# A change to a kernel

A Trainium2 kernel in raw Bass. Each change is traced through the code before it is run; then its result is given, and at the end why.

## The inputs

From the reference program:

~~~python
kernel_name = 'mk_flamingo_gated_d4_seqx_r8_d970b9'
~~~

The reference program's inputs, by name, type and shape:

~~~text
x: float32 [4, 256, 256]
ctx_512: float32 [4, 256, 64]
g_xattn: float32 [4]
g_ffn: float32 [4]
L0_xattn_Wq: float32 [64, 64]
L0_xattn_Wk: float32 [64, 64]
L0_xattn_gamma_raw: float32 []
L0_ffn_gate_w: float32 [16, 256]
L0_ffn_w13: float32 [16, 352, 256]
L0_ffn_w2: float32 [16, 256, 176]
L0_ffn_sw13: float32 [704, 256]
L0_ffn_sw2: float32 [256, 352]
L1_xattn_Wq: float32 [2048, 256]
L1_xattn_w_kc_q: float32 [16, 128, 192]
L1_xattn_w_kc_kv: float32 [16, 128, 64]
L1_xattn_W_qr: float32 [16, 192, 64]
L1_xattn_W_kr: float32 [16, 64, 64]
L1_xattn_Wo: float32 [256, 2048]
L1_ffn_w1: float32 [704, 256]
L1_ffn_w2: float32 [704, 256]
L1_ffn_w3: float32 [256, 704]
L2_xattn_Wc: float32 [256, 256]
L2_xattn_bc: float32 [256]
L2_ffn_W_base: float32 [256, 256]
L2_ffn_b_base: float32 [256]
L2_ffn_W_router: float32 [8, 256]
L2_ffn_A_w: float32 [8, 8, 256]
L2_ffn_B_w: float32 [8, 256, 8]
L3_xattn_Wq: float32 [256, 256]
L3_xattn_Wkv_expand: float32 [512, 64]
L3_xattn_Wout: float32 [256, 256]
L3_ffn_Wr: float32 [256, 8]
L3_ffn_br: float32 [8]
L3_ffn_Wd: float32 [8, 256, 16]
L3_ffn_bd: float32 [8, 16]
L3_ffn_Wu: float32 [8, 16, 256]
L3_ffn_bu: float32 [8, 256]
~~~

## The kernel

This version passes the check below. Parts that the changes do not touch are left out, as marked.

~~~python
from contextlib import ExitStack
import concourse.bass as bass
from concourse import mybir
F32 = mybir.dt.float32
BF16 = mybir.dt.bfloat16
ACT = mybir.ActivationFunctionType
ALU = mybir.AluOpType
AX = mybir.AxisListType.X
P = 128
NB = 4
S = 256
D = 256
TILES = NB * S // P
NH = 16
DC = 64
# ... lines 16 to 28 left out
ROUNDS = 2 * NB
PAIRS = NH // 2
ITEMS = ROUNDS * PAIRS
# ... lines 32 to 40 left out
def causal(n):
    return n >= NB
def job(n):
    return ("lora", n - 1) if n <= NB else ("adapter", n - 1 - NB)
def normalised():
    order = []
    for b in range(NB):
        order += [("graph", b), ("moe", b)]
    order += [("latent", b) for b in range(NB)] + [("ternary", b) for b in range(NB)] + [("late", 0)]
    for n in range(ROUNDS + 1):
        if n + 1 < ROUNDS:
            order.append(("late", n + 1))
        if n:
            order.append(("job", n))
    return order
NORMALISED = normalised()
def after_moe(b):
    return NORMALISED.index(("moe", b + 1) if b + 1 < NB else ("latent", 0))
# ... lines 59 to 62 left out
def latent_fills():
    order = [(6, "kr", 0, 0), (4, "q", 0, 0), (5, "q", 0, 1), (0, "s", 0, 0), (4, "q", 0, 2), (5, "q", 0, 3),
             (2, "s", 0, 1), (7, "turn", 0, 0), (6, "kr", 1, 0)]
    order += [(4 + i % 2, "q", 0, i) for i in range(4, PAIRS1)]
    for n in range(ITEMS1 + 2):
        if n < ITEMS1:
            order.append((4, "t", n // PAIRS1, n % PAIRS1))
        if 1 <= n <= ITEMS1:
            order.append((6, "o", (n - 1) // PAIRS1, (n - 1) % PAIRS1))
        if n + 2 < ITEMS1:
            order.append((2 * (n % 2), "s", (n + 2) // PAIRS1, (n + 2) % PAIRS1))
        if n % PAIRS1 == TURN1_AT and n // PAIRS1 + 1 < NB:
            order.append((6, "turn", n // PAIRS1 + 1, 0))
        if n + Q_AHEAD < ITEMS1:
            order.append((6, "q", (n + Q_AHEAD) // PAIRS1, n % PAIRS1))
        if n >= 2 and (n - 2) % PAIRS1 == 0:
            order.append((7, "y", (n - 2) // PAIRS1, 0))
    return order
def heads_of(p):
    c, jj, e = p // 4, p // 2 % 2, p % 2
    return c, e, (2 * jj, 2 * jj + 1)
def late_fills():
# ... lines 85 to 120 stand in the diff
    order = [("fold", 0, k) for k in range(3)] + [("graph", 0, 0), ("fold", 0, 3), ("turn", -1, 0)]
    for b in range(NB):
        order += [("router", b, 0), ("combine", b, 0)]
        if b + 1 < NB:
            order += [("fold", b + 1, k) for k in range(4)] + [("graph", b + 1, 0)]
        else:
            order.append(("abs", 0, 0))
        order.append(("turn", b, 0))
    return [("moe",) + key for key in order]
def all_fills():
    banks = {k: ["start"] for k in range(8)}
    banks[7] += moe_fills()
    for phase in PHASES:
        if phase in ("latent", "late"):
            for bank, what, b, k in latent_fills() if phase == "latent" else late_fills():
                banks[bank].append((phase, what, b, k))
# ... lines 137 to 141 left out
def fills_before(phase, bank):
    for n, key in enumerate(BANK_FILLS[bank]):
        if key[0] in PHASES[PHASES.index(phase):]:
# ... lines 145 to 148 left out
def fill_at(phase, what, b, k=0):
    for bank, keys in BANK_FILLS.items():
        if (phase, what, b, k) in keys:
            return bank, keys.index((phase, what, b, k)) + 1
    raise KeyError((phase, what, b, k))
def build(nc, a, out):
    with ExitStack() as ctx:
# ... lines 156 to 159 left out
        PS = ctx.enter_context(nc.psum_tensor("PS", [P, 8, 512], F32))
# ... lines 161 to 173 left out
        TG = sb("TG", [P, 9])
# ... lines 175 to 219 left out
        for slot in range(2):
            cut = areas(arena, slot * 4352)
            fold_w.append([cut(P, 4, D), cut(96, 2, 4, P), cut(DC, 4, 192), cut(DC, 4, DC),
                           cut(P, 4, DC), cut(P, 4, D)])
        W_d_flat = W_d[:, :, :].rearrange("p a b -> p (a b)")
        cut = areas(arena, 0)
        qT1 = cut(P, 2 * PAIRS1, S)
        PR, PT = cut(P, 2, 1024), cut(P, 2, 1024)
        OT1 = cut(P, 2, S)
        NM1, DEN1 = cut(P, 2, 4), cut(P, 2, 4)
        cut = areas(arena, CH1 * S)
        PL, PLT = cut(P, 2, 1024), cut(P, 2, 1024)
        OTR, XJ = cut(P, 2, S), cut(P, 2, S)
# ... lines 233 to 238 left out
        cut = areas(mlp_w, 0)
# ... lines 240 to 250 left out
        cut = areas(W_d_flat, 0)
# ... lines 252 to 254 left out
        cut = areas(W_g[:, :, :].rearrange("p a b -> p (a b)"), 0)
# ... lines 256 to 261 left out
        bc_2, biasb_2 = cut(P, D), cut(P, D)
        cut = areas(W_u[:, :, :].rearrange("p a b -> p (a b)"), 0)
# ... lines 264 to 274 left out
        cut = areas(mlp_w, 0)
# ... lines 276 to 288 left out
        filled = [sem(f"bank_filled{k}") for k in range(8)]
        drained = [sem(f"bank_drained{k}") for k in range(8)]
# ... lines 291 to 310 left out
        mv_ready, rstd_ready, xn_ready = sem("mv_ready"), sem("rstd_ready"), sem("xn_ready")
# ... lines 312 to 325 left out
        def next_no(phase, b):
            return NORMALISED.index((phase, 0)) + b + 1
        N_FIRST = 3
        @block.sync
        def _(sp):
# ... lines 331 to 368 left out
            for dst, name in ((half_rows, "half_rows"), (KG, "keys_2"), (VG, "values_2"), (wo_2, "wo_2"),
                              (bc_2, "bc_2"), (wb_2, "wb_2"), (ra_2, "ra_2"), (bt_2, "bt_2"),
                              (biasb_2, "biasb_2"), (wq_3, "wq_3"), (wk_3, "wk_3"), (wv_3, "wv_3"),
# ... lines 372 to 375 left out
            for b in range(NB):
                bank, value = fill_at("late", "job_y", NB + 1 + b)
# ... lines 378 to 382 left out
        def _(pool):
            def rstd(n, first=False):
                pool.wait_ge(mv_ready, n + 1)
                if not first:
                    pool.wait_ge(xn_ready, n)
# ... lines 388 to 431 left out
            for n in range(NORMALISED.index(("late", 1)), len(NORMALISED)):
                rstd(n)
        @block.scalar
        def _(act):
# ... lines 436 to 445 left out
            act.activation(TG[:, 0:8], gates[:, 0:8], ACT.Tanh)
            act.activation(TG[:, 8:9], gates[:, 8:9], ACT.Tanh, scale=0.5).then_inc(gates_ready, 1)
# ... lines 448 to 453 left out
            def evacuate(phase, what, b, k, *copies):
                bank, value = fill_at(phase, what, b, k)
                act.wait_ge(filled[bank], value)
                for dst, src in copies:
                    last = act.activation(dst, src, ACT.Copy)
                last.then_inc(drained[bank], 1)
            def fold_out(n, k):
# ... lines 461 to 464 left out
                evacuate("moe", "fold", n, k, (dst, src))
# ... lines 466 to 472 left out
            xt_out(fill_at("moe", "turn", -1)[1], 0)
            for b in range(NB):
# ... lines 475 to 480 left out
                for c in range(PAIRS0):
# ... lines 482 to 493 left out
                    if c == 1:
                        evacuate("moe", "combine", b, 0, (CT[p][:, :], PS[:, 7, 0:P].bitcast(BF16)))
# ... lines 496 to 500 left out
                    if c == TURN_AT:
                        xt_out(fill_at("moe", "turn", b)[1], 1 - p)
            def keys_out(j):
                bank, _ = fill_at("latent", "kr", j)
                evacuate("latent", "kr", j, 0, (KR[:, 2 * j * S:(2 * j + 2) * S], PS[:, bank, :]))
            def query_out(m):
                b, i = m // PAIRS1, m % PAIRS1
                bank, _ = fill_at("latent", "q", b, i)
                evacuate("latent", "q", b, i, (qT1[:, m % (2 * PAIRS1), :], PS[:, bank, 0:S]))
            def latent_turned(b):
                bank, value = fill_at("latent", "turn", b)
# ... lines 512 to 525 left out
            def turned_out(n):
# ... lines 527 to 529 left out
                evacuate("latent", "t", n // PAIRS1, n % PAIRS1,
                         (PT[:, n % 2, :].rearrange("p (e s) -> p e s", e=2), PS[:, 4:6, :]))
            def outputs_out(n):
                evacuate("latent", "o", n // PAIRS1, n % PAIRS1, (OT1[:, n % 2, :], PS[:, 6, 0:S]))
# ... lines 534 to 571 left out
            def late_queries(r):
                what = "q" if causal(r) else "turn"
                bank, value = fill_at("late", what, r)
                act.wait_ge(filled[bank], value)
                masked_out(r, PS[:, bank, :].rearrange("p (c s) -> p c s", c=2)).then_inc(drained[bank], 1)
            def late_values(r):
                bank, value = fill_at("late", "v", r)
                act.wait_ge(filled[bank], value)
                act.wait_ge(pads_set, 2)
                rows = PS[:, bank, :].rearrange("p (n e d) -> p n e d", e=2, d=16)
                slots = VC[r % 2].rearrange("p t f -> p (t f)").rearrange("p (n w) -> p n w", w=64)
                for e in range(2):
                    last = act.activation(slots[:, :, 48 * e:48 * e + 16], rows[:, :, e, :], ACT.Copy)
                last.then_inc(drained[bank], 1)
            def late_exponents(n):
# ... lines 587 to 593 stand in the diff
                    for i in range(2):
                        k, w = 2 * x + i, P if causal(r) and i == 0 else S
                        h = i * NH + 2 * p + x
                        last = act.activation(PL[:, n % 2, k * S:k * S + w], PS[:, bank + x, i * S:i * S + w],
                                              ACT.Exp, bias=NML[:, n % 2, k:k + 1],
                                              accum_out=DENL[:, r % 2, h:h + 1])
                last.then_inc(drained[bank], 1)
# ... lines 601 to 608 stand in the diff
                    last = act.activation(EX[:, i, 0:E3], LG[:, i, 0:E3], ACT.Exp, bias=NMAX[:, i:i + 1],
                                          accum_out=Z[:, i:i + 1])
                last.then_inc(exp_ready, 1)
            def job_mixed(r):
                if job(r)[0] == "lora":
                    evacuate("late", "job_mixed", r, 0, (HWT[:, :], PS[:, 7, 0:S]))
                else:
                    evacuate("late", "job_mixed", r, 0, (HWT[:, :], PS[:, 7, 0:S]),
                             (WT[0:E3, :], PS[0:E3, 7, S:2 * S]))
            def job_turned(r):
                evacuate("late", "job_turn", r, 0, (XJ, PS[:, 7, :].rearrange("p (c s) -> p c s", c=2)))
            act.wait_ge(drained[7], fills_before("late", 7))
            act.wait_ge(late_loaded, LATE)
            masked_out(0, XT[0][:, :, :]).then_inc(queries_ready, 1)
            late_exponents(0)
            late_exponents(1)
# ... lines 625 to 656 stand in the diff
        @block.vector
        def _(dve):
            done = [0, 0]
            parts = [0]
            def part():
# ... lines 662 to 664 left out
            def start(at_):
                done[0], done[1] = at_, 0
# ... lines 667 to 680 left out
            def stats(b):
                link(dve.bn_stats(BN[:, 0, :], X[:, b * 2, :]))
                link(dve.bn_stats(BN[:, 1, :], X[:, b * 2 + 1, :]))
                part()
                dve.bn_aggr(MV[:, 0, :], BN[:, 0, :])
                dve.bn_aggr(MV[:, 1, :], BN[:, 1, :]).then_inc(mv_ready, 1)
            def normalise(n, b, used, bank=7):
                dve.wait_ge(rstd_ready, n + 1)
                if used is not None:
                    dve.wait_ge(filled[bank], used)
                for i in range(2):
                    last = dve.tensor_scalar(XN[:, i, :], X[:, b * 2 + i, :], MV[:, i, 0:1], RS[:, i:i + 1],
                                             ALU.subtract, ALU.mult)
                last.then_inc(xn_ready, 1)
# ... lines 695 to 726 left out
            def graph_norm(b):
                n = NORMALISED.index(("graph", b))
                normalise(n, b, fill_at("moe", "turn", b - 2)[1] if b else None)
                dve.wait_ge(xn_ready, n + 1)
# ... lines 731 to 745 left out
            link(dve.tensor_scalar(CA[:, 2:3], TG[:, 8:9], -0.5, 0.5, ALU.mult, ALU.add))
            link(dve.tensor_tensor(CA[:, 0:1], CA[:, 2:3], TG[:, 0:1], ALU.mult))
            link(dve.tensor_scalar(CA[:, 3:4], TG[:, 8:9], 0.125, 0.125, ALU.mult, ALU.add))
            link(dve.tensor_tensor(CA[:, 1:2], CA[:, 3:4], TG[:, 0:1], ALU.mult))
            link(dve.tensor_scalar(CA[:, 2:3], TG[:, 5:6], 0.5, None, ALU.mult))
            dve.wait_ge(first_loaded, 16 * N_FIRST)
            stats(0)
# ... lines 753 to 756 left out
            stats(0)
            normalise(1, 0, None)
# ... lines 759 to 776 left out
            for b in range(NB):
# ... lines 778 to 806 left out
                for c in range(PAIRS0):
# ... lines 808 to 823 left out
                    if b + 1 < NB:
                        if c == 0:
                            stats(b + 1)
# ... lines 827 to 839 left out
                    if c == GRAPH_AT - 1:
                        stats((b + 1) % NB)
                    if c == GRAPH_AT:
                        normalise(after_moe(b), (b + 1) % NB,
                                  fill_at("moe", "turn", b - 1)[1])
                add_residual("moe", b, TG[:, 4:5])
# ... lines 846 to 864 left out
            def latent_scale(n):
# ... lines 866 to 868 left out
                rows = PR[:, n % 2, :].rearrange("p (k s) -> p k s", k=4)
                dve.tensor_tensor(rows, rows, DEN1[:, n % 2, :].unsqueeze(2).to_broadcast([P, 4, S]), ALU.mult) \
                    .then_inc(probs_scaled, 1)
            def latent_next(b):
                bank, used = fill_at("latent", "turn", b - 1) if b else fill_at("moe", "turn", NB - 1)
                normalise(next_no("latent", b), (b + 1) % NB, used, bank)
            sequence()
            latent_maximum(0)
            stats(1)
# ... lines 878 to 881 left out
            for n in range(ITEMS1 + 2):
                b, p = n // PAIRS1, n % PAIRS1
                if n + 2 < ITEMS1:
                    latent_maximum(n + 2)
                    if p == TURN1_AT - 2 and b + 1 < NB:
                        stats((b + 2) % NB)
# ... lines 888 to 890 left out
                if n >= PAIRS1 and p == 1:
                    output("latent", b - 1, TG[:, 1:2])
            sequence_end()
            def ternary(b, p, nb):
                dve.wait_ge(filled[6], fill("ternary", 6, b, -1))
                for k in range(CH1):
                    if k == 1:
                        stats(nb)
                    if k == 3:
                        normalise(next_no("ternary", b), nb, fill("ternary", 7, b, -1))
# ... lines 901 to 908 left out
            def add_bias(b, bias, gate):
                xb = X[:, 2 * b:2 * b + 2, :]
                link(dve.scalar_tensor_tensor(xb, bias.unsqueeze(1).to_broadcast([P, 2, D]), gate, xb,
                                              ALU.mult, ALU.add))
            def late_norm(r):
                n = NORMALISED.index(("late", r))
                if r == 1:
                    used = fills_before("late", 7)
# ... lines 917 to 925 stand in the diff
                if causal(r):
                    tops = NML[:, n % 2, :].rearrange("p (x i) -> p x i", i=2)
                    dve.tensor_reduce(tops[:, :, 0], PS[:, bank:bank + 2, 0:P], AX, ALU.max, negate=True)
                    dve.tensor_reduce(tops[:, :, 1], PS[:, bank:bank + 2, S:2 * S], AX, ALU.max,
                                      negate=True).then_inc(late_max, 1)
                else:
# ... lines 932 to 937 stand in the diff
                if r:
                    at_, turned = fill_at("late", "den_turn", r - 1)
                    dve.wait_ge(filled[at_], turned)
                dve.reciprocal(DENL[:, r % 2, :], DENL[:, r % 2, :]).then_inc(inverse_ready, 1)
            def divide(r):
                bank, value = fill_at("late", "den", r)
                dve.wait_ge(filled[bank], value)
                for c in range(2):
                    at_, turned = fill_at("late", "o", r, c)
                    dve.wait_ge(drained[at_], turned)
                dve.tensor_tensor(ON, OTR, PS[:, bank, :].rearrange("p (c s) -> p c s", c=2), ALU.mult) \
# ... lines 949 to 959 stand in the diff
                dve.wait_ge(filled[bank], value)
                n = E2 * R2 + E2 if kind == "lora" else E3 * R3 + E3
                found = PS[:, bank, 0:2 * n].rearrange("p (a n) -> p a n", a=2)
                if kind == "lora":
                    dve.tensor_copy(LR[:, :, 0:n], found).then_inc(drained[bank], 1)
                else:
                    dve.tensor_tensor(LR[:, :, 0:n], found, bdr_3.unsqueeze(1).to_broadcast([P, 2, n]), ALU.add) \
                        .then_inc(drained[bank], 1)
                dve.wait_ge(drained[bank], value)
                link(dve.tensor_scalar(LG[:, :, 0:8], LR[:, :, n - 8:n], 0.0 if kind == "lora" else BONUS, None,
                                       ALU.add))
                dve.tensor_reduce(NMAX[:, :], LG[:, :, 0:8], AX, ALU.max, negate=True).then_inc(nmax_ready, 1)
                dve.wait_ge(nmax_ready, NB + r)
            def job_choice(r):
                kind, _ = job(r)
                dve.wait_ge(exp_ready, r)
                if kind == "adapter":
# ... lines 977 to 984 left out
                for i in range(2):
                    last = dve.match_replace(REP[:, i, 0:14], T8[:, i, :], LG[:, i, :],
                                             -3.3e38 if kind == "lora" else 0.0)
                link(last)
                if kind == "lora":
# ... lines 990 to 993 left out
            def job_weights(r):
                kind, _ = job(r)
                link(dve.tensor_reduce(SU[:, :], SC[:, :, 0:8], AX, ALU.add))
                link(dve.reciprocal(SU[:, :], SU[:, :]))
                for i in range(2):
                    last = dve.tensor_scalar(CM[:, i, 0:8], SC[:, i, 0:8], SU[:, i:i + 1],
                                             2.0 if kind == "lora" else 1.0, ALU.mult, ALU.mult)
                link(last)
                for i in range(2):
                    if kind == "lora":
                        w = CM[:, i, 0:E2].unsqueeze(2).to_broadcast([P, E2, R2])
                        last = dve.tensor_tensor(HW[:, i, 0:E2 * R2].rearrange("p (e r) -> p e r", e=E2),
                                                 LR[:, i, 0:E2 * R2].rearrange("p (e r) -> p e r", e=E2), w,
                                                 ALU.mult)
                    else:
                        w = CM[:, i, 0:E3].unsqueeze(2).to_broadcast([P, E3, R3])
                        last = dve.scalar_tensor_tensor(HW[:, i, :].rearrange("p (e r) -> p e r", e=E3),
                                                        LR[:, i, 0:E3 * R3].rearrange("p (e r) -> p e r", e=E3),
                                                        0.0, w, ALU.max, ALU.mult)
                last.then_inc(weighted, 1)
            def job_output(r):
                kind, of = job(r)
                bank, value = fill_at("late", "job_y", r)
                dve.wait_ge(filled[bank], value)
                xb = X[:, 2 * of:2 * of + 2, :]
                dve.scalar_tensor_tensor(xb, PS[:, bank, :].rearrange("p (a d) -> p a d", a=2),
                                         TG[:, 6:7] if kind == "lora" else TG[:, 7:8], xb,
                                         ALU.mult, ALU.add).then_inc(drained[bank], 1)
                dve.wait_ge(drained[bank], value)
# ... lines 1023 to 1059 stand in the diff
            job_down(ROUNDS)
            job_choice(ROUNDS)
            job_weights(ROUNDS)
            job_output(ROUNDS)
            sequence_end()
        @block.tensor
        def _(pe):
# ... lines 1067 to 1083 left out
            def begin(phase, what, b, k=0):
                bank, value = fill_at(phase, what, b, k)
                pe.wait_ge(drained[bank], value - 1)
                return bank
            def fold(n, k):
# ... lines 1089 to 1091 left out
                begin("moe", "fold", n, k)
# ... lines 1093 to 1109 left out
            def graph_turn(b):
                pe.wait_ge(masked, b + 1)
                bank = begin("moe", "graph", b)
# ... lines 1113 to 1117 left out
            def turn(n, drain):
                pe.wait_ge(xn_ready, n + 1)
# ... lines 1120 to 1131 left out
            turn(1, fill_at("moe", "turn", -1)[1] - 1)
# ... lines 1133 to 1135 left out
            for b in range(NB):
                p = b % 2
                begin("moe", "router", b)
# ... lines 1139 to 1176 left out
                for c in range(PAIRS0):
# ... lines 1178 to 1180 left out
                    if c == 1:
                        pe.wait_ge(comb_ready, b + 1)
                        begin("moe", "combine", b)
# ... lines 1184 to 1197 left out
                    elif c == GRAPH_AT:
                        pe.wait_ge(abs_ready, 1)
                        bank = begin("moe", "abs", 0)
                        mm(PS[:, bank, 0:4], ones[:, :], absum[:, :], start=True, stop=True) \
                            .then_inc(filled[bank], 1)
                    if c == TURN_AT:
                        turn(after_moe(b), fill_at("moe", "turn", b)[1] - 1)
# ... lines 1205 to 1207 left out
            def latent_keys(j):
                if j == 0:
                    pe.wait_ge(kv_ready, 3 * NB)
                bank = begin("latent", "kr", j)
# ... lines 1212 to 1214 left out
            def latent_turn(b):
                pe.wait_ge(xn_ready, next_no("latent", b) + 1)
                bank = begin("latent", "turn", b)
# ... lines 1218 to 1222 left out
            def latent_query(m):
                b, i = m // PAIRS1, m % PAIRS1
                if i == 0:
                    at_, turned = fill_at("latent", "turn", b - 1) if b else fill_at("moe", "turn", NB - 1)
                    pe.wait_ge(drained[at_], turned)
                bank = begin("latent", "q", b, i)
# ... lines 1229 to 1232 left out
            def latent_scores(n):
                b, i = n // PAIRS1, n % PAIRS1
                if i == 0 and b % 2 == 0:
                    at_, keys = fill_at("latent", "kr", b // 2)
                    pe.wait_ge(drained[at_], keys)
                at_, query = fill_at("latent", "q", b, i)
                pe.wait_ge(drained[at_], query)
                bank = begin("latent", "s", b, i)
                for t in range(2):
                    for e in range(2):
                        rows = slice(e * DC, (e + 1) * DC)
                        last = mm(PS[:, bank + e, t * S:(t + 1) * S],
                                  qT1[rows, n % (2 * PAIRS1), t * P:(t + 1) * P], KR[rows, b * S:(b + 1) * S],
                                  start=True, stop=True)
                last.then_inc(filled[bank], 1)
            def latent_turned(n):
                pe.wait_ge(probs_scaled, n + 1)
                bank = begin("latent", "t", n // PAIRS1, n % PAIRS1)
                if n == 0:
                    at_, query = fill_at("latent", "q", 0, PAIRS1 - 1)
                    pe.wait_ge(drained[at_], query)
# ... lines 1254 to 1260 left out
            def latent_values(n):
                b = n // PAIRS1
                at_, turned = fill_at("latent", "t", b, n % PAIRS1)
                pe.wait_ge(drained[at_], turned)
                bank = begin("latent", "o", b, n % PAIRS1)
# ... lines 1266 to 1271 left out
            def latent_output(n):
                b, i = n // PAIRS1, n % PAIRS1
                at_, values = fill_at("latent", "o", b, i)
                pe.wait_ge(drained[at_], values)
                bank, _ = fill_at("latent", "y", b)
                if i == 0:
                    begin("latent", "y", b)
# ... lines 1279 to 1309 left out
            for bank, value in (fill_at("latent", "turn", NB - 2), fill_at("latent", "s", NB - 1, PAIRS1 - 2),
# ... lines 1311 to 1313 left out
            def ternary(b, p, nb):
# ... lines 1315 to 1335 left out
                turn(next_no("ternary", b), fill("ternary", 7, b, -1))
# ... lines 1337 to 1339 left out
            def late_scores(n):
                r, p = n // PAIRS, n % PAIRS
# ... lines 1342 to 1344 left out
                elif p == 0:
                    for what in ("q", "k") if causal(r) else ("turn",):
                        at_, value = fill_at("late", what, r)
                        pe.wait_ge(drained[at_], value)
                keys = KC[r % 2] if causal(r) else KG[:, :, r % NB * S:(r % NB + 1) * S]
                bank = begin("late", "s", r, p)
                for i in range(2):
                    w = P if causal(r) and i == 0 else S
                    for x, j in enumerate(tiles):
                        rows = slice(32 * j, 32 * j + 32)
                        last = mm(PS[:, bank + x, i * S:i * S + w], QM[r % 2][rows, e, c, i * P:(i + 1) * P],
                                  keys[rows, c, 0:w], start=i == 0 or not causal(r), stop=not causal(r),
                                  skip_group_check=True)
                if causal(r):
# ... lines 1359 to 1361 left out
                                      start=False, stop=True, skip_group_check=True)
                last.then_inc(filled[bank], 1)
            def late_turned(n):
                r, p = n // PAIRS, n % PAIRS
                at_, value = fill_at("late", "s", r, p)
# ... lines 1367 to 1384 stand in the diff
                if p % 4 == 0:
                    begin("late", "o", r, c)
                for t in range(2):
                    q0 = P if causal(r) and t == 1 else 0
                    for x, j in enumerate(tiles):
                        h = 8 * c + 2 * j + e
                        if causal(r):
                            v = VC[r % 2][:, t, 32 * h:32 * h + 32]
                        else:
                            at_ = h // 4 * 48 + 16 - 16 * e
                            v = VG[:, r % NB * 2 + t, at_:at_ + 32]
                        col = x * 512 + t * S
                        last = mm(PS[32 * j:32 * j + 32, 6, q0:S], v, PLT[:, n % 2, col:col + S - q0],
# ... lines 1398 to 1400 left out
            def late_turn(r):
                turn(NORMALISED.index(("late", r)), fill_at("late", "turn", r)[1] - 1)
            def late_query(r):
                at_, value = fill_at("late", "turn", r)
                pe.wait_ge(drained[at_], value)
                bank = begin("late", "q", r)
                for g in range(2):
                    for c in range(2):
                        last = mm(PS[:, bank, g * S:(g + 1) * S], wq_3[:, c, g * P:(g + 1) * P],
                                  XT[r % 2][:, c, :], start=c == 0, stop=c == 1)
                last.then_inc(filled[bank], 1)
            def late_keys(r):
                bank = begin("late", "k", r)
                context = ctxT[0:DC, r % NB * S:(r % NB + 1) * S]
                for g in range(2):
                    last = mm(PS[:, bank, g * S:(g + 1) * S], wk_3[:, g * P:(g + 1) * P], context,
                              start=True, stop=True)
                last.then_inc(filled[bank], 1)
            def late_context(r):
                bank = begin("late", "v", r)
# ... lines 1421 to 1424 left out
            def denominators_turn(r):
                pe.wait_ge(inverse_ready, r + 1)
                bank = begin("late", "den_turn", r)
# ... lines 1428 to 1431 left out
            def denominators(r):
                at_, value = fill_at("late", "den_turn", r)
                pe.wait_ge(drained[at_], value)
                bank = begin("late", "den", r)
                for c in range(2):
                    last = mm(PS[:, bank, c * S:(c + 1) * S], sel_den[:, c, :], RDT, start=True, stop=True)
                last.then_inc(filled[bank], 1)
            def late_output(r):
                at_, value = fill_at("late", "den", r)
                pe.wait_ge(drained[at_], value)
                bank = begin("late", "y", r)
                wo = wo_3 if causal(r) else wo_2
                for i in range(2):
                    for c in range(2):
                        last = mm(PS[:, bank, i * D:(i + 1) * D], ON[:, c, i * P:(i + 1) * P], wo[:, c, :],
                                  start=c == 0, stop=c == 1)
                last.then_inc(filled[bank], 1)
            def job_turn(r):
                turn(NORMALISED.index(("job", r)), fill_at("late", "job_turn", r)[1] - 1)
            def job_down(r):
                lora = job(r)[0] == "lora"
                at_, value = fill_at("late", "job_turn", r)
                pe.wait_ge(drained[at_], value)
                bank = begin("late", "job_down", r)
                n = E2 * R2 + E2 if lora else E3 * R3 + E3
                for i in range(2):
                    y = PS[:, bank, i * n:(i + 1) * n]
                    for c in range(2):
                        last = mm(y, XJ[:, c, i * P:(i + 1) * P], (ra_2 if lora else dr_3)[:, c, :],
                                  start=c == 0, stop=c == 1)
                last.then_inc(filled[bank], 1)
            def job_mixed(r):
                kind, _ = job(r)
                pe.wait_ge(weighted, r)
                bank = begin("late", "job_mixed", r)
                for i in range(2):
                    last = pe.transpose(PS[:, bank, i * P:(i + 1) * P], HW[:, i, :], ident[:, :])
                    if kind == "adapter":
                        last = pe.transpose(PS[0:E3, bank, S + i * P:S + (i + 1) * P], CM[:, i, 0:E3], ident[:, :])
                last.then_inc(filled[bank], 1)
            def job_y(r):
                lora = job(r)[0] == "lora"
                at_, value = fill_at("late", "job_mixed", r)
                pe.wait_ge(drained[at_], value)
                bank = begin("late", "job_y", r)
                for i in range(2):
                    y = PS[:, bank, i * D:(i + 1) * D]
                    tokens = slice(i * P, (i + 1) * P)
                    if lora:
                        mm(y, HWT[:, tokens], bt_2, start=True, stop=False)
                        for c in range(2):
                            last = mm(y, XJ[:, c, tokens], wb_2[:, c, :], start=False, stop=c == 1)
                    else:
                        mm(y, HWT[:, tokens], wu_3, start=True, stop=False)
                        last = mm(y, WT[:, tokens], bu_3, start=False, stop=True)
                last.then_inc(filled[bank], 1)
            late_scores(0)
            late_scores(1)
# ... lines 1490 to 1523 stand in the diff
            job_mixed(ROUNDS)
            job_y(ROUNDS)
def kernel(**inputs):
    import ml_dtypes
# ... lines 1528 to 1587 left out
    arrays["bc_2"] = np.broadcast_to(g["L2_xattn_bc"], (P, D))
# ... lines 1589 to 1593 left out
    arrays["biasb_2"] = np.broadcast_to(g["L2_ffn_b_base"], (P, D))
# ... lines 1595 to 1601 left out
    den = np.zeros((NH, 2, P), f32)
    for p in range(PAIRS):
        c, e, tiles = heads_of(p)
        for x, j in enumerate(tiles):
            den[2 * p + x, c, 32 * j + 16 * e:32 * j + 16 * e + 16] = 1.0
    arrays["sel_den"] = den
# ... lines 1608 to 1611 left out
    aps = {k[3:]: nc.dram_tensor(k, v.shape, mybir.dt.from_np(v.dtype), kind="ExternalInput").ap()
           for k, v in arrays.items()}
    out = nc.dram_tensor("out", (NB * S, D), F32, kind="ExternalOutput").ap()
# ... lines 1615 to 1617 left out
~~~

## The check

Each version is built for the chip and then run in the instruction-level simulator with its race detector on. The run must end, and the outputs must be finite and agree with the reference within bounds. A version can fail by a data race, a semaphore race, a deadlock, NaN or inf, wrong values, a read of memory that it has not written, or a refusal by the build. The simulator fills memory that was never written with NaN and refuses most reads of bytes that still belong to an earlier tile.

## Change 1, to the kernel above

~~~diff
--- before.py
+++ after.py
@@ -85,36 +85,36 @@
     order = [(0, "s", 0, 0), (2, "s", 0, 1)]
     for n in range(ITEMS + 1):
         r, p = n // PAIRS, n % PAIRS
-        if n < ITEMS:
-            order.append((4, "t", r, p))
-        if n and (n - 1) % 4 == 3:
-            order.append((6, "o", (n - 1) // PAIRS, (n - 1) % PAIRS // 4))
         ahead = r + 1 < ROUNDS
-        if p == 1 and ahead:
+        if n + 2 < ITEMS:
+            order.append((2 * (n % 2), "s", (n + 2) // PAIRS, (n + 2) % PAIRS))
+        if p == 0 and ahead:
             order.append((7, "turn", r + 1, 0))
+        if p == 1 and r:
+            order.append((7, "den", r - 1, 0))
         if p == 2 and ahead and causal(r + 1):
             order.append((7, "q", r + 1, 0))
         if p == 3 and ahead and causal(r + 1):
+            order.append((7, "k", r + 1, 0))
+        if p == 5 and r:
+            order.append((7, "job_turn", r, 0))
+        if p == 6 and r:
+            order.append((7, "job_down", r, 0))
+        if n < ITEMS:
+            order += [(4, "t", r, p), (5, "tb", r, p)]
+        if n and (n - 1) % 4 == 3:
+            order.append((6, "o", (n - 1) // PAIRS, (n - 1) % PAIRS // 4))
+        if p == 1 and r > 1:
+            order.append((7, "job_mixed", r - 1, 0))
+        if p == 2 and r:
+            order.append((7, "y", r - 1, 0))
+        if p == 3 and r > 1:
+            order.append((7, "job_y", r - 1, 0))
+        if p == 4 and ahead and causal(r + 1):
             order.append((7, "v", r + 1, 0))
-        if p == 7 and r:
-            order.append((7, "job_y", r, 0))
-        if n + 2 < ITEMS:
-            order.append((2 * (n % 2), "s", (n + 2) // PAIRS, (n + 2) % PAIRS))
-        if p == 0 and r:
-            order.append((7, "den", r - 1, 0))
-        if p == 1 and r:
-            order.append((7, "y", r - 1, 0))
-        if p == 2 and ahead and causal(r + 1):
-            order.append((7, "k", r + 1, 0))
-        if p == 3 and r:
-            order.append((7, "job_turn", r, 0))
-        if p == 4 and r:
-            order.append((7, "job_down", r, 0))
-        if p == 6 and r:
-            order.append((7, "job_mixed", r, 0))
         if p == 7:
             order.append((7, "den_turn", r, 0))
-    order.append((7, "y", ROUNDS - 1, 0))
+    order += [(7, "den", ROUNDS - 1, 0), (7, "job_mixed", ROUNDS - 1, 0), (7, "job_y", ROUNDS - 1, 0), (7, "y", ROUNDS - 1, 0)]
     order += [(7, "job_" + step, ROUNDS, 0) for step in ("turn", "down", "mixed", "y")]
     return order
 def moe_fills():
@@ -587,7 +587,7 @@
                 r, p = n // PAIRS, n % PAIRS
                 act.wait_ge(late_max, n + 1)
                 if n >= 2:
-                    bank, value = fill_at("late", "t", (n - 2) // PAIRS, (n - 2) % PAIRS)
+                    bank, value = fill_at("late", "tb", (n - 2) // PAIRS, (n - 2) % PAIRS)
                     act.wait_ge(filled[bank], value)
                 bank = 2 * (n % 2)
                 for x in range(2):
@@ -601,8 +601,7 @@
             def late_turned(n):
                 r = n // PAIRS
                 w = 384 if causal(r) else 512
-                rows = PLT[:, n % 2, :].rearrange("p (x s) -> p x s", x=2)
-                evacuate("late", "t", r, n % PAIRS, (rows[:, :, 0:w], PS[:, 4:6, 0:w]))
+                evacuate("late", "t", r, n % PAIRS, (PLT[:, n % 2, 0:w], PS[:, 4, 0:w]))
             def job_exp(r):
                 act.wait_ge(nmax_ready, NB + r)
                 for i in range(2):
@@ -625,32 +624,34 @@
             for n in range(ITEMS + 1):
                 r, p = n // PAIRS, n % PAIRS
                 ahead = r + 1 < ROUNDS
-                if n < ITEMS:
-                    late_turned(n)
-                if n and (n - 1) % 4 == 3:
-                    c = (n - 1) % PAIRS // 4
-                    evacuate("late", "o", (n - 1) // PAIRS, c, (OTR[:, c, :], PS[:, 6, 0:S]))
-                if p == 1 and ahead:
+                if p == 0 and ahead:
                     if causal(r + 1):
                         xt_out(fill_at("late", "turn", r + 1)[1], (r + 1) % 2)
                     else:
                         late_queries(r + 1)
                 if p == 2 and ahead and causal(r + 1):
                     late_queries(r + 1)
+                if p == 3 and ahead and causal(r + 1):
                     evacuate("late", "k", r + 1, 0,
                              (KC[(r + 1) % 2], PS[:, 7, :].rearrange("p (c s) -> p c s", c=2)))
-                if p == 3 and ahead and causal(r + 1):
-                    late_values(r + 1)
+                if p == 5 and r:
+                    job_turned(r)
+                if p == 7 and r:
+                    job_exp(r)
+                if n < ITEMS:
+                    late_turned(n)
+                if n and (n - 1) % 4 == 3:
+                    c = (n - 1) % PAIRS // 4
+                    evacuate("late", "o", (n - 1) // PAIRS, c, (OTR[:, c, :], PS[:, 6, 0:S]))
                 if n + 2 < ITEMS:
                     late_exponents(n + 2)
-                if p == 3 and r:
-                    job_turned(r)
-                if p == 5 and r:
-                    job_exp(r)
-                if p == 6 and r:
-                    job_mixed(r)
+                if p == 1 and r > 1:
+                    job_mixed(r - 1)
+                if p == 4 and ahead and causal(r + 1):
+                    late_values(r + 1)
                 if p == 7:
                     evacuate("late", "den_turn", r, 0, (RDT, PS[0:NH, 7, 0:S]))
+            job_mixed(ROUNDS - 1)
             job_turned(ROUNDS)
             job_exp(ROUNDS)
             job_mixed(ROUNDS)
@@ -917,9 +918,9 @@
                 else:
                     used = fill_at("late", "job_turn" if r > 2 else "turn", r - 2 if r > 2 else 1)[1]
                 normalise(n, r % NB, used)
-                if not causal(r):
-                    dve.wait_ge(xn_ready, n + 1)
-                    add_bias(r, bc_2, TG[:, 2:3])
+            def late_bias(r):
+                dve.wait_ge(xn_ready, NORMALISED.index(("late", r)) + 1)
+                add_bias(r, bc_2, TG[:, 2:3])
             def late_maximum(n):
                 r, bank = n // PAIRS, 2 * (n % 2)
                 dve.wait_ge(filled[bank], fill_at("late", "s", r, n % PAIRS)[1])
@@ -932,6 +933,12 @@
                     dve.tensor_reduce(NML[:, n % 2, :],
                                       PS[:, bank:bank + 2, :].rearrange("p x (i s) -> p (x i) s", i=2), AX,
                                       ALU.max, negate=True).then_inc(late_max, 1)
+            def late_turned(n):
+                r = n // PAIRS
+                w = 384 if causal(r) else 512
+                bank, value = fill_at("late", "tb", r, n % PAIRS)
+                dve.wait_ge(filled[bank], value)
+                dve.tensor_copy(PLT[:, n % 2, 512:512 + w], PS[:, bank, 0:w]).then_inc(drained[bank], 1)
             def inverses(r):
                 bank, value = fill_at("late", "s", r, PAIRS - 1)
                 dve.wait_ge(drained[bank], value)
@@ -949,11 +956,11 @@
                     .then_inc(drained[bank], 1)
             def job_norm(r):
                 n = NORMALISED.index(("job", r))
-                kind, of = job(r)
-                normalise(n, of, fill_at("late", "turn", min(r + 1, ROUNDS - 1))[1])
-                if kind == "lora":
-                    dve.wait_ge(xn_ready, n + 1)
-                    add_bias(of, biasb_2, TG[:, 6:7])
+                what, at_ = ("turn", r + 1) if r + 1 < ROUNDS else ("job_turn", r - 1)
+                normalise(n, job(r)[1], fill_at("late", what, at_)[1])
+            def job_bias(r):
+                dve.wait_ge(xn_ready, NORMALISED.index(("job", r)) + 1)
+                add_bias(job(r)[1], biasb_2, TG[:, 6:7])
             def job_down(r):
                 kind, _ = job(r)
                 bank, value = fill_at("late", "job_down", r)
@@ -1023,37 +1030,48 @@
             def mixed(r):
                 output("late", r, TG[:, 3:4] if causal(r) else TG[:, 2:3])
             sequence()
+            late_maximum(0)
+            stats(1)
+            late_maximum(1)
+            late_norm(1)
             add_bias(0, bc_2, TG[:, 2:3])
-            stats(1)
-            late_norm(1)
-            late_maximum(0)
-            late_maximum(1)
+            late_bias(1)
             for n in range(ITEMS):
                 r, p = n // PAIRS, n % PAIRS
-                if p == 2 and r:
+                if p == 3 and r:
                     mixed(r - 1)
-                    stats(job(r)[1])
-                if p == 5 and r:
-                    job_down(r)
-                if p == 6 and r:
-                    job_choice(r)
-                    job_weights(r)
+                if p == 4 and r > 1:
+                    job_output(r - 1)
                 if n + 2 < ITEMS:
                     late_maximum(n + 2)
-                if p == 0 and r:
+                if p == 1 and r:
                     divide(r - 1)
-                if p == 2 and r:
+                late_turned(n)
+                if p == 0:
+                    if 0 < r and not causal(r + 1):
+                        late_bias(r + 1)
+                    if r > 1:
+                        job_weights(r - 1)
+                if p == 3 and r:
+                    stats(job(r)[1])
+                if p == 4 and r:
                     job_norm(r)
+                if p == 5:
+                    if r and job(r)[0] == "lora":
+                        job_bias(r)
+                    if r + 2 < ROUNDS:
+                        stats((r + 2) % NB)
                 if p == 6:
+                    if r:
+                        job_down(r)
                     inverses(r)
                     if r + 2 < ROUNDS:
-                        stats((r + 2) % NB)
-                if p == 7:
-                    if r:
-                        job_output(r)
-                    if r + 2 < ROUNDS:
                         late_norm(r + 2)
+                if p == 7 and r:
+                    job_choice(r)
             divide(ROUNDS - 1)
+            job_weights(ROUNDS - 1)
+            job_output(ROUNDS - 1)
             mixed(ROUNDS - 1)
             stats(NB - 1)
             job_norm(ROUNDS)
@@ -1367,18 +1385,22 @@
                 pe.wait_ge(drained[at_], value)
                 bank = begin("late", "t", r, p)
                 for x in range(2):
+                    if x == 1:
+                        last.then_inc(filled[bank], 1)
+                        begin("late", "tb", r, p)
                     for t in range(2):
                         first = 1 if causal(r) and t == 1 else 0
                         for i in range(first, 2):
                             col = (2 * x + i) * S + t * P
                             last = pe.transpose(PS[:, bank + x, t * S + (i - first) * P:t * S + (i - first + 1) * P],
                                                 PL[:, n % 2, col:col + P], ident[:, :])
-                last.then_inc(filled[bank], 1)
+                last.then_inc(filled[bank + 1], 1)
             def late_values(n):
                 r, p = n // PAIRS, n % PAIRS
                 c, e, tiles = heads_of(p)
-                at_, value = fill_at("late", "t", r, p)
-                pe.wait_ge(drained[at_], value)
+                for half_ in ("t", "tb"):
+                    at_, value = fill_at("late", half_, r, p)
+                    pe.wait_ge(drained[at_], value)
                 if p == 0 and causal(r):
                     at_, value = fill_at("late", "v", r)
                     pe.wait_ge(drained[at_], value)
@@ -1490,34 +1512,37 @@
             for n in range(ITEMS + 1):
                 r, p = n // PAIRS, n % PAIRS
                 ahead = r + 1 < ROUNDS
+                if n + 2 < ITEMS:
+                    late_scores(n + 2)
+                if p == 0 and ahead:
+                    late_turn(r + 1)
+                if p == 1 and r:
+                    denominators(r - 1)
+                if p == 2 and ahead and causal(r + 1):
+                    late_query(r + 1)
+                if p == 3 and ahead and causal(r + 1):
+                    late_keys(r + 1)
+                if p == 5 and r:
+                    job_turn(r)
+                if p == 6 and r:
+                    job_down(r)
                 if n < ITEMS:
                     late_turned(n)
                 if n:
                     late_values(n - 1)
-                if p == 1 and ahead:
-                    late_turn(r + 1)
-                if p == 2 and ahead and causal(r + 1):
-                    late_query(r + 1)
-                if p == 3 and ahead and causal(r + 1):
+                if p == 1 and r > 1:
+                    job_mixed(r - 1)
+                if p == 2 and r:
+                    late_output(r - 1)
+                if p == 3 and r > 1:
+                    job_y(r - 1)
+                if p == 4 and ahead and causal(r + 1):
                     late_context(r + 1)
-                if p == 7 and r:
-                    job_y(r)
-                if n + 2 < ITEMS:
-                    late_scores(n + 2)
-                if p == 0 and r:
-                    denominators(r - 1)
-                if p == 1 and r:
-                    late_output(r - 1)
-                if p == 2 and ahead and causal(r + 1):
-                    late_keys(r + 1)
-                if p == 3 and r:
-                    job_turn(r)
-                if p == 4 and r:
-                    job_down(r)
-                if p == 6 and r:
-                    job_mixed(r)
                 if p == 7:
                     denominators_turn(r)
+            denominators(ROUNDS - 1)
+            job_mixed(ROUNDS - 1)
+            job_y(ROUNDS - 1)
             late_output(ROUNDS - 1)
             job_turn(ROUNDS)
             job_down(ROUNDS)
~~~

### Trace

1. Hunks in order.
- `late_fills`: reorders bank 7's fills, adds `(5, "tb", r, p)`, moves `job_mixed`, `job_y` and `y` into the next round, and adds a tail for round 7.
- ACT `late_exponents`: waits on `tb` of n-2 instead of `t`.
- ACT `late_turned`: copies only PS bank 4 into `PLT[:, n%2, 0:w]`.
- ACT loop: reordered.
- DVE: `late_bias` and `job_bias` split off; a new `late_turned` copies bank 5 to `PLT[:, n%2, 512:512+w]`; `job_norm` gets a new `used`; the loop is reordered.
- PE `late_turned`: increments `filled[4]` after x=0 and `filled[5]` after x=1. `late_values` waits for both halves.
- PE loop: reordered.

2. Bank 7 list against PE order. In a round r of 2 to 6 the list gives: p0 `turn(r+1)`; p1 `den(r-1)`, `job_mixed(r-1)`; p2 `q`, `y(r-1)`; p3 `k`, `job_y(r-1)`; p4 `v`; p5 `job_turn(r)`; p6 `job_down(r)`; p7 `den_turn(r)`. PE issues `late_turn`, `denominators`, `job_mixed`, `late_query`, `late_output`, `late_keys`, `job_y`, `late_context`, `job_turn`, `job_down`, `denominators_turn` at those same p and on the same sides of the transposes. At n=64 (r=8, p=0) neither adds a bank 7 fill. The tail is den, job_mixed, job_y, y for 7, then job 8, and PE matches. Banks 0, 2, 4, 5 and 6 follow the order scores, t, tb, values on both sides.

3. The split transpose. For x=0 the destination is `PS[:, bank, ...]` with bank 4; `last.then_inc(filled[bank], 1)` falls at x=1 on the last x=0 transpose. `begin("late", "tb", r, p)` discards its return, so `bank` stays 4, x=1 writes bank 5, and `filled[bank + 1]` is `filled[5]`. Each semaphore gets one increment per item. DVE's `fill_at` returns 5 and drains 5. The offsets 0 and 512 are those of `col = x * 512 + t * S`. Causal w=384 holds 256 columns of t=0 and 128 of t=1; non-causal is 512. DVE may read PSUM and write SBUF.

4. Does `tb` skip an earlier user of bank 5? Latent `t` writes `PS[:, 4:6, :]` and drains only `drained[4]`. PE runs `begin("late", "t")`, which waits on `drained[4]`, before `begin(... "tb")`, which adds bank 5's own list. The ternary fills are left out; the printed waits cover both semaphores. ACT on bank 4 and DVE on bank 5 are different banks, so the collision rule of the Trainium skill's PSUM page is not touched.

5. Reuse of PL and PLT. `late_exponents(n)` overwrites `PL[n%2]` after `filled[5]` of n-2, the last of that item's transposes; the Trainium skill's TensorE page states that MATMULs complete in program order, so the x=0 transposes are done as well. DVE writes `PLT[n%2]` after `filled[5]` of n. PE issued `late_values(n-2)` in trip n-1, before those transposes. The readers wait on both `("t", "tb")`.

6. First trips. DVE does max(0), stats(1), max(1), late_norm(1), biases 0 and 1. ACT's exponents 0 and 1 need only the two maxima. PE trip 0: scores(2) needs `drained` of s(0), then `late_turn(1)` needs `xn_ready` from late_norm(1). Then ACT `late_queries(1)`, and transposes of item 0. DVE max(2) needs scores(2), issued first. No cycle. The bias on batch 0 follows late 0's normalise, and batch 1's follows `wait_ge(xn_ready, ...)`.

7. Middle trip, r=5 (n=40 to 47), for a cycle.
- p0: PE scores(42), turn(6) (late_norm(6) was in round 4 p6); ACT `xt_out`, t(40), o(4,1); DVE max(42), tb(40), job_weights(4), whose choice was at round 4 p7.
- p1: PE denominators(4) on drained den_turn(4); DVE divide(4) needs that fill and o(4,1), drained at ACT p0. PE job_mixed(4) needs `weighted` 4 and divide's drain; ACT drains it after exponents(43), which needs DVE max(43), earlier than divide.
- p2: query(6) after that drain, ACT drains, PE late_output(4).
- p3: DVE mixed(4) drains y before max(45); PE keys(6) waits on it after issuing scores(45); ACT drains k; PE job_y(4).
- p4: DVE job_output(4) drains; PE late_context waits; ACT `late_values` drains v; DVE job_norm(5).
- p5: PE job_turn(5) needs xn_ready and drained v; ACT job_turned precedes t(45).
- p6: PE job_down; DVE max(48), tb(46), job_down(5), inverses(5) (exponents(47) ran in ACT p5), late_norm(7).
- p7: ACT job_exp needs `nmax_ready` from p6; DVE job_choice needs `exp_ready`; PE den_turn needs `inverse_ready` and drained job_down. ACT drains it at the end.
No DVE or ACT wait ahead of its copy of item n names a PE fill placed after item n's transposes.

8. Last trips. n=64: PE values(63), ACT o(7,1). Then PE den(7), DVE divide(7), job_weights(7), PE job_mixed(7), ACT job_mixed(7), PE job_y(7), DVE job_output(7), PE y(7), DVE mixed(7), stats(3), job_norm(8), PE job_turn(8). Orders agree; `weighted` reaches 7 before its wait.

9. The normalisation order. `NORMALISED` wants late1, late2, job1, late3, job2 and so on, late7, job5, job6, job7, job8. The code runs late_norm(1), late_norm(2) in round 0, then job_norm(r) at p4 and late_norm(r+2) at p6. The tail as written above has one slip: late7 is paired with n=6, but `("late", n+1)` for n=6 precedes job 6, while the code runs late7 in round 5 p6, after job5. `("late", n + 1)` at n=6 comes directly after job5 of n=5, so the list reads job5, late7, job6. It matches.

10. For r of 1 or more late_norm(r+2) waits on `filled` of job_turn(r), XN's last reader; late_norm(2) waits on that of turn(1). job_norm(r) waits on turn(r+1), and for 7 and 8 on job_turn 6 and 7; each is the preceding normalise's reader. Can stats at p5 overwrite MV while job_norm's `tensor_scalar` still reads it, for an adapter job with no `job_bias`? DVE `late_turned` at p5 precedes stats and waits on `tb`, which PE issues after job_turn(r), which waited for that `xn_ready`. Closed.

11. X's values. Round 2 to 5 p5 runs stats on batch r-2 after job_output(r-1) at p4, which adds lora to batch r-2. Bias 2 and 3 come at rounds 1 and 2 p0 (`0 < r and not causal(r + 1)`), after their normalise and before mixed. job_bias covers jobs 1 to 4, after xn_ready. stats(job) at p3 follows mixed(r-1). No batch loses or repeats a bias.

12. Longer-lived job buffers. LR, written in round r p6, is read by job_weights in r+1 p0 and next written r+1 p6. HW and CM written in r+1 p0 are read by PE job_mixed at p1. XJ, written in r p5, is read by lora job_y in r+1 p3 and rewritten at r+1 p5 after `filled` job_turn. HWT is written at p1 and read at p3. ON and OTR: divide at p1, OTR rewritten at p4 after PE's `tb` waits, ON read at p2. The choice's scratch (lines left out) has no other printed writer between p7 and p0.

13. Query and key slots. QM[(r+1)%2] is rewritten at p0 after turn's fill, and PE had issued round r-1's last scores in trip 8r-3. VC is rewritten at p4, after values(r-1,7) of trip 8r. DENL[r%2] starts again in round r-1 p6, after den_turn(r-2). Closed.

14. No fault is found. The riskiest access is DVE's new write of `PLT[:, n % 2, 512:512 + w]`, closed by its wait on `filled[5]` and by PE's wait for both halves. What remains is whether the left-out ternary lines use bank 5, and hidden scratch aliasing. The forecast is a pass.

Verdict before the run: it passes the check (chance of passing: 83 in 100).

### Result

The version passed the check. It also gave the right result on a Trainium2 chip.

## Why change 1 passed

A near version deadlocked:

~~~text
DeadlockException: Deadlock detected!
simulate(): machine quiescent with 25 timeline(s) still parked — deadlock:
  core 0 I-122: parked on SemWait { wait: SyncWait { sync_type: semaphore, id: 115, ant_name: Some("bank_drained7"), wait_mode: sem_ge_imm, wait_value: Some(100), wait_reg: None }, receive_overhead_ns: 0 }
  core 0 I-1381: parked on SemWait { wait: SyncWait { sync_type: semaphore, id: 107, ant_name: Some("bank_filled7"), wait_mode: sem_ge_imm, wait_value: Some(66), wait_reg: None }, receive_overhead_ns: 8 }
[cut]
~~~

From that version to this one:

~~~diff
--- before.py
+++ after.py
@@ -1039,4 +1039,8 @@
             for n in range(ITEMS):
                 r, p = n // PAIRS, n % PAIRS
+                if p == 3 and r:
+                    mixed(r - 1)
+                if p == 4 and r > 1:
+                    job_output(r - 1)
                 if n + 2 < ITEMS:
                     late_maximum(n + 2)
@@ -1050,9 +1054,6 @@
                         job_weights(r - 1)
                 if p == 3 and r:
-                    mixed(r - 1)
                     stats(job(r)[1])
                 if p == 4 and r:
-                    if r > 1:
-                        job_output(r - 1)
                     job_norm(r)
                 if p == 5:
~~~

The easiest place to break is the new place of the key fill's `begin`. In trip p=3, PE issues `late_keys(r + 1)` before `late_turned(n)`. Its `begin` waits until the previous bank 7 fill, `y(r-1)`, is drained, and DVE drains that in `mixed(r - 1)`. DVE's own `late_turned(n)` waits on `filled[5]`, which PE sets only after passing `late_keys`. So `mixed(r - 1)` must stand ahead of `late_turned(n)` on DVE. Here `if p == 3 and r: mixed(r - 1)` opens the trip.

The near version put it after `late_turned(n)`. PE then waited for the drain of y and DVE for the tb fill. The first such trip is r=3, n=27, the first with `causal(r + 1)`.

The message fits: counted from the start of the late list, `k` of round 4 is fill 22 of bank 7 and `job_y` of job 5 is fill 56. The difference, 34, equals 100 minus 66. I-1381, waiting on `bank_filled7` 66, is therefore likely ACT's key evacuation, and I-122 likely the sync queue's wait before storing batch 0. The PE and DVE waits themselves are cut.

`job_output` closes no cycle in either place: PE's `late_context` comes after the transposes at p=4. That move alone is not run. The rule comes from the code's queue order, and the message agrees.

The trace in hindsight. The forecast was right. Step 7 decided it: "DVE mixed(4) drains y before max(45)" beside keys(6) is the right line. Its closing sentence tests only waits on later PE fills, not PE waits on later DVE drains, and step 14 ranks PLT instead.
Step 1, false: it has `y` moved into the next round, but the old list already held `y` of r-1 in round r; it only moves from p=1 to p=2.
Step 2, false: "In a round r of 2 to 6" with q, k and v; these need `causal(r + 1)`, so rounds 3 to 6.
Step 9, false: "late7, job5, job6" (job5 precedes late7, corrected in the same step), and "late_norm(1), late_norm(2) in round 0"; `late_norm(1)` runs before the loop.
Step 13, false for rounds 3 to 6: "rewritten at p0 after turn's fill" holds only where `causal(r + 1)` is false; otherwise `late_queries(r + 1)` writes QM at p=2 after q's fill, so the slot is free there too.
Steps 4 and 12 leaned on left-out lines (whether ternary uses bank 5, the choice's scratch); the simulator pass settles these for the checker, and the chip gave the right result.

To carry over. When per-item work is split so that a second engine also waits on the producer each trip, check that every drain the producer needs before that item stands ahead of the new wait on that engine's queue.
